# A change to a kernel

A Trainium2 kernel in raw Bass. Each change is traced through the code before it is run; then its result is given, and at the end why.

## The inputs

From the reference program:

~~~python
kernel_name = 'mk_vit_tower_d1_tok_img1024_r4_d0eb12'
~~~

The reference program's inputs, by name, type and shape:

~~~text
x: float32 [8, 3, 256, 256]
L0_tok_scharr: float32 [2, 1, 3, 3]
L0_attn_Wq: float32 [256, 256]
L0_attn_bq: float32 [256]
L0_attn_Wk: float32 [256, 256]
L0_attn_bk: float32 [256]
L0_attn_Wv: float32 [256, 256]
L0_attn_bv: float32 [256]
L0_attn_Wp: float32 [16, 16]
L0_ffn_ln_gamma: float32 [256]
L0_ffn_ln_beta: float32 [256]
L0_ffn_fc1_q: int32 [256, 1024]
L0_ffn_fc1_scales: float32 [2, 1024]
L0_ffn_fc1_bias: float32 [1024]
L0_ffn_fc2_q: int32 [1024, 256]
L0_ffn_fc2_scales: float32 [8, 256]
L0_ffn_fc2_bias: float32 [256]
~~~

## The kernel

This version passes the check below. Parts that the changes do not touch are left out, as marked.

~~~python
import concourse.bass as bass
from concourse import mybir
from contextlib import ExitStack
def vit_tower_kernel(nc, x, scharr, Wq, bq, Wk, bk, Wv, bv, Wp, ln_gamma, ln_beta,
                     fc1_q, fc1_scales, fc1_bias, fc2_q, fc2_scales, fc2_bias, out):
    fp32 = mybir.dt.float32
    fp32r = mybir.dt.float32r
    i32 = mybir.dt.int32
    ALU = mybir.AluOpType
    ACT = mybir.ActivationFunctionType
    AX = mybir.AxisListType
    P = 128
    B, C, N, E = x.shape
    NT = N // P
    KE = E // P
    D = Wp.shape[0]
    HEADS = E // D
    HPT = P // D
    F = fc1_q.shape[1]
    FT = F // P
    PAIRS = B // 2
    COLS = 2 * N
    EPS = 1e-5
    GRAY = (0.2989, 0.587, 0.114)
    Q_SCALE = float(D) ** -0.5
    SPLIT = 3 * D
    HALF = P // 2
    NCOL = HALF + SPLIT
    UNITS = HEADS // 2
    VW = D + 1
    OROWS = 32
    SLOTS = B * UNITS
    AHEAD = 10
    GROUPS = B * 4
    XBUF = 4
    PBUF = 11
    OBUF = 6
# ... lines 38 to 46 left out
    ident = at("ident", 16, [P, P], fp32)
# ... lines 48 to 72 left out
    negrow = at("negrow", 18.75, [NCOL, 2, N], fp32r)
    b2 = at("b2", 20.75, [P, E], fp32)
    att = at("att", 21.75, [P, 2, E], fp32)
    negmax = at("negmax", 23.75, [P, 2, UNITS, 2, NT], fp32)
    recip = at("recip", 24, [P, 2, HEADS], fp32)
    negsplit = at("negsplit", 24.125, [P, NT, NCOL], fp32)
    vals = at("vals", 25, [P, B, NT, HEADS * VW + 16], fp32)
# ... lines 80 to 84 left out
    halo = at("halo", 89.25, [96, B, E], fp32r)
# ... lines 86 to 97 left out
    qs = at("qs", 143, [P, 2, UNITS, COLS], fp32r)
    ks = at("ks", 175, [P, 2, UNITS, COLS], fp32r)
    halo_x = at("halo_x", 143, [32, B, E], fp32)
# ... lines 101 to 109 left out
    wp_rep = at("wp_rep", 172.5, [P, D], fp32)
    probs = at("probs", 43, [P, PBUF, NT * N], fp32)
    otr_b = at("otr_b", 65, [P, 2, N], fp32)
    otr_a = at("otr_a", 139, [P, 4, N], fp32)
# ... lines 114 to 131 left out
    def otr_of(G):
        r = G % OBUF
        return otr_a[:, r] if r < 4 else otr_b[:, r - 4]
    ctx = ExitStack()
    with ctx:
        def sem(name):
            return ctx.enter_context(nc.semaphore(name))
        bank = [ctx.enter_context(nc.psum_tensor(f"bank{r}", [P, COLS], fp32)) for r in range(8)]
        p2 = bank[3:7]
        av = bank[7]
# ... lines 142 to 181 left out
        s_store = [sem(f"qk_stored{i}") for i in range(4)]
        s_load = [[sem(f"qk_loaded{r}{m}") for m in range(KE)] for r in range(2)]
        s_ent = sem("ring_filled")
        s_done = sem("ring_freed")
        s_neg = sem("neg_rows_copied")
        s_split = sem("neg_max_split")
        s_p2 = sem("p2_scores")
# ... lines 189 to 194 stand in the diff
        s_w2s = sem("w2_scaled")
        s_w2r = sem("w2_ready")
        s_b2 = sem("b2_halved")
        s_bn = sem("statistics2")
        s_mv2 = sem("moments2")
        s_n3 = sem("n3_ready")
        s_nt = sem("nt_ready")
# ... lines 202 to 210 left out
        turns = []
        for p in range(-1, PAIRS):
            if p + 1 < PAIRS:
                turns.extend(("tok", p + 1, i) for i in range(2 if p >= 0 else 4))
            if p >= 0:
                if p + 1 < PAIRS:
                    turns.extend(("xt", p, kf) for kf in range(KE))
                    turns.extend(("tok", p + 1, i) for i in (2, 3))
                for i in range(6):
                    turns.append(("qkv", p, i))
                    if (p, i) == XT_LAST:
                        turns.extend(("xt", p + 1, kf) for kf in range(KE))
        turn = {key: n for n, key in enumerate(turns)}
        last_turns = [[key for key in turns if turn[key] % 4 == r][-1] for r in range(4)]
# ... lines 225 to 230 left out
            n = turn[key]
            if n >= 4:
                eng.wait_ge(s_free[n % 4], n // 4)
        def wait_read(eng, key):
            n = turn[key]
            eng.wait_ge(s_free[n % 4], n // 4 + 1)
        def filled(key):
# ... lines 238 to 265 stand in the diff
            if neg_after(s):
                entries.append(("neg",) + neg_after(s))
            if out_after(s):
                entries.append(("out",) + out_after(s))
            if s in N3_AT:
                entries.append(("n3",) + N3_AT[s])
        for p in range(1, PAIRS):
            entries.extend(("n3", p, kf) for kf in range(KE))
        entry = {key: n for n, key in enumerate(entries)}
        assert len(entry) == len(entries)
        drained = {key: n for n, key in enumerate(key for key in entries if key[0] != "neg")}
        ebank, before, held = {}, {}, {}
# ... lines 278 to 284 stand in the diff
            held[r] = key
        in_b = [[key for key in entries if ebank[key] == r and not (key[0] == "n3" and key[1] >= 1)][-1] for r in range(3)]
        def entry_bank(key):
            return bank[ebank[key]]
        def wait_entry(eng, key):
            eng.wait_ge(s_ent, entry[key] + 1)
        def wait_drained(eng, key):
            if key[0] == "neg":
# ... lines 293 to 302 stand in the diff
        block = ctx.enter_context(nc.Block())
        @block.sync
        def _(eng):
            def load_x(b):
                if b >= XBUF:
                    eng.wait_ge(s_gray, b - XBUF + 1)
                eng.dma_start(xr[:, b % XBUF], x[b].rearrange("c (t p) w -> p c t w", p=P)).then_inc(s_x[b % XBUF], 16)
            def store_qk(p, i):
                op, m = QKV[i]
                wait_read(eng, ("qkv", p, i))
                for part, src in enumerate((qk_h, qk_l)):
                    eng.dma_start(qk_dram[p, op, part, m * P:(m + 1) * P, :], src[:, i, :].bitcast(fp32)).then_inc(s_store[i], 16)
            def load_qk(p, m, k):
# ... lines 316 to 320 left out
                src = qk_dram[p, op, part, m * P:(m + 1) * P, :].rearrange("(u v d) t -> v d u t", v=2, d=D)[v]
# ... lines 322 to 325 left out
            def load_ffn(layer, part):
                q, sc, tiles = ((fc1_q, fc1_scales, KE), (fc2_q, fc2_scales, FT))[layer]
                lo, hi = (part % 2) * tiles // 2, (part % 2 + 1) * tiles // 2
                n = KE * F // tiles
                if part < 2:
                    src = q.rearrange("(k p) n -> p k n", p=P)[:, lo:hi]
                    eng.dma_start(wraw[:, lo * n:hi * n].rearrange("p (k n) -> p k n", k=hi - lo), src).then_inc(s_wraw, 16)
                else:
                    src = sc[lo:hi].rearrange("(a g) n -> a (g n)", a=1).broadcast_to([P, (hi - lo) * n])
                    eng.dma_start(wscale[:, lo * n:hi * n], src).then_inc(s_wraw, 16)
            eng.dma_start(s_all[:], scharr.rearrange("k o a b -> o (k a b)").broadcast_to([P, 18])).then_inc(s_scharr, 16)
# ... lines 337 to 340 left out
            eng.dma_start(wp_rep[:], Wp.unsqueeze(0).broadcast_to([HPT, D, D])).then_inc(s_wpd, 16)
# ... lines 342 to 346 left out
            for t in range(NT):
                eng.dma_start(bv2[:, t, :], bv.rearrange("(a n) -> a n", a=1).broadcast_to([P, E])).then_inc(s_wld, 16)
            for dst, src in ((gamma, ln_gamma), (beta, ln_beta), (b1col, fc1_bias)):
                eng.dma_start(dst[:], src.rearrange("(m p) -> p m", p=P), allow_slow_non_contiguous=True).then_inc(s_small, 16)
            eng.dma_start(b2[:], fc2_bias.rearrange("(a n) -> a n", a=1).broadcast_to([P, E])).then_inc(s_small, 16)
            for b in range(4, B):
# ... lines 353 to 363 left out
            eng.wait_ge(s_glp, B - 2)
# ... lines 365 to 376 left out
            wait_filled(eng, ("qkv", PAIRS - 1, 0))
            for i in range(2):
                eng.wait_ge(s_store[i], 32 * PAIRS)
            for part in range(4):
                load_ffn(0, part)
            for s in range(SLOTS):
                for p in (2, 3):
                    first = UNITS * (2 * p - 3) + 4
                    for m in range(KE):
                        k = s - first - 4 * m
                        if 0 <= k < 4:
                            if k == 0:
                                stored(p, m)
# ... lines 390 to 401 stand in the diff
                    eng.wait_ge(s_osb, 4 * p + j + 1)
                    eng.dma_start(out[2 * p + b, h * P:(h + 1) * P, :], osb[:, h, b * E:(b + 1) * E]).then_inc(s_out[h], 16)
            for r in range(2):
                eng.wait_ge(s_out[r], 32 * PAIRS)
        @block.gpsimd
        def _(eng):
            chain = [0]
            def link(ins):
                chain[0] += 1
                ins.then_inc(s_pl, 1)
                eng.wait_ge(s_pl, chain[0])
            eng.memset(ident[:], 0.0).then_inc(s_zero, 1)
# ... lines 414 to 418 left out
            eng.affine_select(out=ident[:], in_=ident[:], compare_op=ALU.not_equal, fill=1.0,
# ... lines 420 to 432 left out
            for dy in range(3):
                for dx in range(3):
                    w = s_all[:, 9 + 3 * dy + dx:9 + 3 * dy + dx + 1]
                    dst = bandp[:, dy - 1, dx] if dy else band1[:, dx]
                    ins = eng.tensor_scalar(dst, masks[:, dy], w, 0.5, ALU.mult, ALU.mult)
# ... lines 438 to 440 left out
            eng.memset(vals[:, :, :, 0:HEADS * VW].rearrange("p b t (h v) -> p (b t) h v", v=VW)[:, :, :, D:VW], 1.0).then_inc(s_zero, 1)
            eng.memset(vals[:].rearrange("p b t n -> p (b t) n")[:, :, HEADS * VW:], 0.0).then_inc(s_zero, 1)
            eng.wait_ge(s_wpd, 48)
            diag = wp_diag[:].rearrange("p (h e) -> p h e", e=D)
            link(eng.affine_select(out=diag, in_=wp_rep[:].unsqueeze(1).broadcast_to([P, HPT, D]), compare_op=ALU.is_ge, fill=0.0,
                                   base=0, pattern=[[-D, HPT], [0, D]], channel_multiplier=1))
            eng.affine_select(out=diag, in_=diag, compare_op=ALU.is_ge, fill=0.0,
                              base=D - 1, pattern=[[D, HPT], [0, D]], channel_multiplier=-1).then_inc(s_diag, 1)
            def gray_low(b):
                p = b // 2
                eng.wait_ge(s_grayh, b + 1)
                if p >= 2:
                    wait_filled(eng, ("tok", p - 2, 3))
                eng.tensor_tensor(gray_l[:, p % 2, :, b % 2, 1:E + 1], gray[:, b % 2],
                                  gray_h[:, p % 2, :, b % 2, 1:E + 1].bitcast(fp32), ALU.subtract).then_inc(s_glp, 1)
            def tok_rstd(p, t):
                js = slice(2 * t, 2 * t + 2)
                eng.wait_ge(s_mv, NT * p + t + 1)
                link(eng.tensor_scalar(vareps[:, js], mv[:, js, 1], EPS, 1.0, ALU.add, ALU.mult))
                eng.tensor_tensor(rstd[:, js], vareps[:, js], mhalf[:, js], ALU.pow).then_inc(s_rstd, 1)
            def split_max(b, half):
                u = 2 * b + half
                wait_drained(eng, ("head", UNITS * b + 4 * half + 3, 1))
                if u >= 1:
                    wait_entry(eng, ("neg", (u - 1) // 2, (u - 1) % 2))
                src = negmax[:, b % 2, half * 4:(half + 1) * 4].rearrange("p u v t -> p v t u")
                hi, lo = ([negsplit[:, :, HALF * v + 4 * part:HALF * v + 4 * part + 4] for v in range(2)] for part in range(2))
                for v in range(2):
                    ins = eng.tensor_scalar(hi[v].bitcast(fp32r), src[:, v], 1.0, 0.0, ALU.mult, ALU.add)
                link(ins)
                for v in range(2):
                    ins = eng.tensor_tensor(lo[v], src[:, v], hi[v], ALU.subtract)
# ... lines 473 to 479 stand in the diff
                var = mv[:, :, 1]
                if i == 0:
                    eng.wait_ge(s_mv2, p + 1)
                    link(eng.tensor_scalar(vareps[:], var, EPS, 1.0, ALU.add, ALU.mult))
                    link(eng.tensor_tensor(rstd[:], vareps[:], mhalf[:], ALU.pow))
                elif i == 1:
                    link(eng.tensor_tensor(share[:], rstd[:], rstd[:], ALU.mult))
                    link(eng.tensor_tensor(share[:], share[:], var, ALU.mult))
                    link(eng.tensor_scalar(share[:], share[:], EPS, 1.0, ALU.add, ALU.mult))
                elif i == 2:
                    link(eng.tensor_tensor(rstd2[:], share[:], mhalf[:], ALU.pow))
                elif i == 3:
                    eng.tensor_tensor(rboth[:], rstd[:], rstd2[:], ALU.mult)
                    eng.tensor_scalar(rplus[:, p], rstd[:], 1.0, 1.0, ALU.add, ALU.mult)
                    link(eng.tensor_scalar(nmean[:], mv[:, :, 0], -1.0, 0.0, ALU.mult, ALU.add))
                    link(eng.tensor_tensor(nshift[:, p], nmean[:], rstd[:], ALU.mult))
                else:
                    for j in (2 * i - 8, 2 * i - 7):
                        ins = eng.tensor_scalar(n3[p][:, j // 2, j % 2, :], hid[:, p, j // 2, j % 2, :], nmean[:, j:j + 1], rboth[:, j:j + 1],
                                                ALU.add, ALU.mult)
                    if i == 4:
                        link(ins)
                    else:
                        ins.then_inc(s_n3, 1)
                        eng.wait_ge(s_n3, p + 1)
            def residual(p, j):
                h = hid[:, p, j // 2, j % 2, :]
                link(eng.tensor_scalar(h, h, rplus[:, p, j:j + 1], nshift[:, p, j:j + 1], ALU.mult, ALU.add))
                eng.tensor_tensor(h, h, b2[:], ALU.add).then_inc(s_res, 1)
            def w1_step(i):
                k, i = i // 6, i % 6
                cols = slice(k * F, (k + 1) * F)
                full = w1full[:, cols]
                if i == 0:
# ... lines 514 to 517 left out
                    link(eng.tensor_scalar(full, wraw[:, cols], -128.0, 1.0, ALU.add, ALU.mult))
                elif i in (1, 2):
                    h = slice((i - 1) * F // 2, i * F // 2)
                    ins = eng.tensor_tensor(full[:, h], full[:, h], wscale[:, cols][:, h], ALU.mult)
# ... lines 522 to 526 left out
                elif i == 3:
                    link(eng.tensor_scalar(w1_h[:, k], full, 1.0, 0.0, ALU.mult, ALU.add))
                else:
                    h = slice((i - 4) * F // 2, (i - 3) * F // 2)
                    eng.tensor_tensor(w1_l[:, k, h], full[:, h], w1_h[:, k, h].bitcast(fp32), ALU.subtract).then_inc(s_w1r, 1)
            def w2_step(i):
                k, i = i // 6, i % 6
                cols = slice(k * F, (k + 1) * F)
                full = wraw[:, cols].bitcast(fp32)
                w2h, w2l = (w[:].rearrange("p f e -> p (f e)")[:, cols] for w in (w2_h, w2_l))
                if i == 0:
                    eng.wait_ge(s_wraw, 16 * 8)
                    link(eng.tensor_scalar(full, wraw[:, cols], -128.0, 0.5, ALU.add, ALU.mult))
                elif i in (1, 2):
                    h = slice((i - 1) * F // 2, i * F // 2)
                    link(eng.tensor_tensor(full[:, h], full[:, h], wscale[:, cols][:, h], ALU.mult))
                elif i == 3:
                    link(eng.tensor_scalar(w2h, full, 1.0, 0.0, ALU.mult, ALU.add))
                else:
                    h = slice((i - 4) * F // 2, (i - 3) * F // 2)
                    eng.tensor_tensor(w2l[:, h], full[:, h], w2h[:, h].bitcast(fp32), ALU.subtract).then_inc(s_w2r, 1)
# ... lines 548 to 553 left out
            gray_low(4)
            gray_low(5)
            tok_rstd(2, 0)
            tok_rstd(2, 1)
            gray_low(6)
            gray_low(7)
            tok_rstd(3, 0)
# ... lines 561 to 573 stand in the diff
                    eng.wait_ge(s_small, 16 * 4)
                    link(eng.tensor_scalar(b2[:], b2[:], 0.5, 0.0, ALU.mult, ALU.add))
                if s in spare:
# ... lines 577 to 588 stand in the diff
            for p in range(PAIRS):
                for j in range(4):
                    residual(p, j)
                if p + 2 < PAIRS:
                    for i in range(6):
                        normalise(p + 2, i)
        @block.vector
        def _(eng):
            chain = [0]
            def link(ins):
                chain[0] += 1
                ins.then_inc(s_dv, 1)
                eng.wait_ge(s_dv, chain[0])
# ... lines 602 to 609 left out
            for dy in range(3):
                for dx in range(3):
                    w = s_all[:, 3 * dy + dx:3 * dy + dx + 1]
                    if dy == 0:
                        ins = eng.tensor_scalar(band[:, dx], masks[:, dy], w, None, ALU.mult)
                    else:
                        ins = eng.scalar_tensor_tensor(out=band[:, dx], in0=masks[:, dy], scalar=w,
                                                       in1=band[:, dx], op0=ALU.mult, op1=ALU.add)
                link(ins)
            link(eng.tensor_scalar(band_h[:, 0], band[:], 0.5, None, ALU.mult))
            eng.scalar_tensor_tensor(out=band_l[:, 0].rearrange("p d j -> p (d j)"), in0=band[:].rearrange("p d j -> p (d j)"),
                                     scalar=0.5, in1=band_h[:, 0].rearrange("p d j -> p (d j)").bitcast(fp32),
                                     op0=ALU.mult, op1=ALU.subtract).then_inc(s_band, 1)
            def gray_add(b):
                g = gray[:, b % 2]
                eng.wait_ge(s_gray0, b + 1)
                link(eng.scalar_tensor_tensor(out=g, in0=xr[:, b % XBUF, 1], scalar=GRAY[1], in1=g, op0=ALU.mult, op1=ALU.add))
                eng.scalar_tensor_tensor(out=g, in0=xr[:, b % XBUF, 2], scalar=GRAY[2], in1=g, op0=ALU.mult, op1=ALU.add).then_inc(s_gray, 1)
# ... lines 628 to 636 left out
            for t in range(NT):
                dy = 2 if t == 0 else 0
                ins = eng.tensor_tensor(halo_p[:, t], halo_m[:, t].unsqueeze(1).broadcast_to([P, 2, 3]),
                                        s_all[:].rearrange("p (k a) -> p k a", k=2)[:, :, 3 * dy:3 * dy + 3], ALU.mult)
            link(ins)
            link(eng.tensor_reduce(halo_w[:], halo_p[:].rearrange("p t k x -> p (t k) x"), AX.X, ALU.add))
            link(eng.tensor_scalar(halo_wh[:], halo_w[:], 0.5, None, ALU.mult))
            link(eng.scalar_tensor_tensor(out=halo_wl[:], in0=halo_w[:], scalar=0.5, in1=halo_wh[:].bitcast(fp32),
                                          op0=ALU.mult, op1=ALU.subtract))
# ... lines 646 to 656 left out
            link(eng.tensor_reduce(picked[:], ident[:].rearrange("p (v c r u) -> p u v c r", v=2, c=8, r=2)[:, :, :, 0], AX.XY, ALU.add))
# ... lines 658 to 667 left out
            halo_low(slice(0, 2), 1)
            gray_add(2)
            gray_add(3)
            halo_low(slice(2, B), 2)
# ... lines 672 to 674 left out
            def weights(op):
# ... lines 676 to 678 left out
                cols = slice(op * E, (op + 1) * E)
                link(eng.tensor_scalar(wqk_h[:, :, cols], folded, scale, None, ALU.mult))
                eng.scalar_tensor_tensor(out=wqk_l[:, :, cols], in0=folded, scalar=scale, in1=wqk_h[:, :, cols].bitcast(fp32),
                                         op0=ALU.mult, op1=ALU.subtract).then_inc(s_wready, 1)
                eng.wait_ge(s_fold, 3)
                eng.tensor_scalar(qk_bias[:, op], bank[0][:, KE * op:KE * (op + 1)], scale, None, ALU.mult).then_inc(s_wready, 1)
            def edges(p, t):
                wait_read(eng, ("tok", p, 2 * t))
                wait_read(eng, ("tok", p, 2 * t + 1))
# ... lines 688 to 699 left out
            def tok_normalise(p, t):
# ... lines 701 to 703 left out
                for j in (2 * t, 2 * t + 1):
                    ins = eng.tensor_scalar(xn[:, j // 2, j % 2, :], hid[:, p, j // 2, j % 2, :], mv[:, j, 0:1], rstd[:, j:j + 1],
                                            ALU.subtract, ALU.mult)
# ... lines 707 to 712 left out
            def qkv_out(p, i):
                key = ("qkv", p, i)
                if QKV[i] is None:
                    b = 2 * p + i - 4
                    wait_filled(eng, key)
                    for t in range(NT):
                        dst = vals[:, b, t, 0:HEADS * VW].rearrange("p (h v) -> p h v", v=VW)[:, :, 0:D]
                        src = turn_bank(key)[:, t * E:(t + 1) * E].rearrange("p (h d) -> p h d", d=D)
                        ins = eng.tensor_tensor(dst, src, bv2[:, t].rearrange("p (h d) -> p h d", d=D), ALU.add)
# ... lines 722 to 729 left out
            def largest(k):
                b, u = k // UNITS, k % UNITS
                if b >= 2 and u % 4 == 0:
                    eng.wait_ge(s_split, 2 * (b - 2) + u // 4 + 1)
                for v in range(2):
                    key = ("head", k, v)
                    wait_entry(eng, key)
                    eng.tensor_reduce(negmax[:, b % 2, u, v], entry_bank(key)[:, :].rearrange("p (t k) -> p t k", t=NT),
                                      AX.X, ALU.max, negate=True).then_inc(s_done, 1)
            def scale_out(b, t):
                u = NT * b + t
                key = ("out", b, t)
                wait_entry(eng, key)
                v = entry_bank(key)[:, :].rearrange("p (h r) -> p h r", r=OROWS)
                link(eng.reciprocal(recip[:, t], v[:, :, D]))
                if u >= 2:
# ... lines 746 to 754 stand in the diff
                    eng.wait_ge(s_h2, 2 * NT * (p + 1))
                    if p >= 1:
                        eng.wait_ge(s_mv2, p)
                    eng.bn_stats(stats[:, j, :], hid[:, p, j // 2, j % 2, :]).then_inc(s_bn, 1)
                else:
                    eng.wait_ge(s_bn, 4 * (p + 1))
                    if p >= 1:
# ... lines 762 to 765 left out
            def nt_parts(p, kf):
# ... lines 767 to 777 left out
                eng.tensor_scalar(ntf[:, kf], entry_bank(key)[:, :], gamma[:, kf:kf + 1], beta[:, kf:kf + 1], ALU.mult, ALU.add).then_inc(s_done, 1)
# ... lines 779 to 797 left out
            tok_normalise(0, 1)
            for op in range(2):
                weights(op)
            for p in range(PAIRS):
                more = p + 1 < PAIRS
                if more:
                    edges(p + 1, 0)
# ... lines 805 to 815 stand in the diff
                    if i == 0 and p + 2 < PAIRS:
# ... lines 817 to 824 stand in the diff
            for s in range(END):
                if s + AHEAD < SLOTS:
# ... lines 827 to 832 stand in the diff
                    if first <= s < first + 5:
                        moments2(p, s - first)
                if s in N3_AT:
                    nt_parts(*N3_AT[s])
            for n in range(PAIRS * FT):
                y_low(n)
                for p in range(2, PAIRS):
# ... lines 840 to 849 left out
        def _(eng):
# ... lines 851 to 860 left out
            def gray_scale(b):
# ... lines 862 to 864 left out
                elif b >= 4:
                    eng.wait_ge(s_glp, b - 3)
                eng.activation(gray[:, b % 2], xr[:, b % XBUF, 0], ACT.Copy, scale=GRAY[0]).then_inc(s_gray0, 1)
            def gray_high(b):
                p = b // 2
                eng.wait_ge(s_gray, b + 1)
                if p >= 2:
                    wait_filled(eng, ("tok", p - 2, 3))
# ... lines 873 to 876 left out
            def edge(p, i):
                key = ("tok", p, i)
# ... lines 879 to 887 left out
            def xt_high(p, kf):
                key = ("xt", p, kf)
                wait_filled(eng, key)
                if p == PAIRS - 1:
                    wait_filled(eng, ("tok", p, 3))
                elif p >= 1:
                    wait_filled(eng, ("qkv", p - 1, 5))
                eng.activation(norms_of(p)[0][:, kf], turn_bank(key)[:, :], ACT.Copy).then_inc(s_hi, 1)
            def qk_high(p, i):
                op, m = QKV[i]
                key = ("qkv", p, i)
# ... lines 899 to 902 left out
            def exp_head(n):
                eng.wait_ge(s_p2, n // 2 + 1)
                if n == 0:
                    eng.wait_ge(s_gray, B)
                if n >= PBUF:
                    eng.wait_ge(s_av, (n - PBUF) // 4 + 1)
                eng.activation(probs[:, n % PBUF], p2[n % 4][:, :], ACT.Exp).then_inc(s_exp, 1)
            def neg_rows(b, half):
                key = ("neg", b, half)
                wait_entry(eng, key)
                if b >= 1:
                    eng.wait_ge(s_p2, UNITS * (b - 1) + 4 * (half + 1))
                eng.activation(negrow[:, half], entry_bank(key)[0:NCOL, 0:N], ACT.Copy).then_inc(s_neg, 1)
            def copy_av(G):
# ... lines 917 to 924 stand in the diff
                src = bank[F1_BANKS[n % 3]][:, :]
                eng.wait_ge(s_f1, n + 1)
                if p >= 2:
                    eng.wait_ge(s_f2, 4 * (p - 1))
                eng.activation(y_h[:, p % 2, f], src, ACT.Silu, bias=b1col[:, f:f + 1])
                if n >= 2:
                    eng.wait_ge(s_y, n - 1)
# ... lines 932 to 937 left out
            halo_high(slice(0, 2))
# ... lines 939 to 943 left out
            halo_high(slice(2, B))
# ... lines 945 to 950 left out
            for p in range(PAIRS):
# ... lines 952 to 957 left out
                if p + 2 < PAIRS:
                    gray_scale(2 * p + 4)
                if more:
                    edge(p + 1, 2)
                    edge(p + 1, 3)
                if p + 2 < PAIRS:
                    gray_high(2 * p + 4)
# ... lines 965 to 976 stand in the diff
                if s % 2 == 1 and 3 <= s < SLOTS - 1:
                    copy_av((s - 3) // 2)
                if neg_after(s):
                    neg_rows(*neg_after(s))
            eng.activation(unused[:], ident[:, 0:1], ACT.Silu)
            eng.wait_ge(s_small, 16 * 4)
            for n in range(PAIRS * FT):
                silu(n)
        @block.tensor
        def _(eng):
# ... lines 987 to 991 left out
            def tok(p, i):
                t, k = i // 2, i % 2
                key = ("tok", p, i)
                wait_freed(eng, key)
                if p == 0 and i == 1:
                    eng.wait_ge(s_band1, 1)
                if i == 0:
                    if p == 0:
                        eng.wait_ge(s_glv, 2)
                    else:
                        eng.wait_ge(s_glp, 2 * p)
                dst = turn_bank(key)[:, :].rearrange("p (b e) -> p b e", b=2)
                product(dst, [((band_h[:, k, dx], band_l[:, k, dx]),
                               (gray_h[:, p % 2, t, :, dx:dx + E], gray_l[:, p % 2, t, :, dx:dx + E])) for dx in range(3)], more_after=True)
                if p == 0 and i == 0:
                    eng.wait_ge(s_halo_b, 1)
                    eng.wait_ge(s_halo_l, 1)
                if p == 1 and i == 0:
                    eng.wait_ge(s_halo_l, 2)
                eng.matmul(dst, halo_b[:, t, k], halo[:, 2 * p:2 * p + 2, :], start=False, stop=True).then_inc(filled(key), 1)
            def keep_busy(n):
                for i in range(n):
                    eng.transpose(bank[7][:, 0:P], ident[:], ident[:])
            def xt(p, kf):
# ... lines 1016 to 1019 left out
                for b in range(2):
                    for t in range(NT):
                        c = (NT * b + t) * P
                        ins = eng.transpose(turn_bank(key)[:, c:c + P], xn[:, t, b, kf * P:(kf + 1) * P], ident[:])
                ins.then_inc(filled(key), 1)
            def qkv(p, i):
                key = ("qkv", p, i)
# ... lines 1027 to 1031 left out
                if QKV[i] is None:
# ... lines 1033 to 1039 left out
                    op, m = QKV[i]
                    c = op * E + m * P
                    ins = product(turn_bank(key)[:, :], [((wqk_h[:, kf, c:c + P], wqk_l[:, kf, c:c + P]), (xh[:, kf], xl[:, kf]))
                                                         for kf in range(KE)])
                ins.then_inc(filled(key), 1)
            def scores_by_query(k):
                b, u = k // UNITS, k % UNITS
# ... lines 1047 to 1054 stand in the diff
                        ins = eng.matmul(entry_bank(("head", k, v))[:, t * N:(t + 1) * N], qs[rows, r, u, c + t * P:c + (t + 1) * P],
                                         ks[rows, r, u, c:c + N], start=True, stop=True)
                        if t == NT - 1:
                            ins.then_inc(s_ent, 1)
            def scores_by_key(s):
                b, u = s // UNITS, s % UNITS
                r, c = (b // 2) % 2, (b % 2) * N
# ... lines 1062 to 1067 stand in the diff
                    for q in ((0,), (1, 2))[s]:
                        wait_read(eng, last_turns[q])
                if n >= 4:
                    eng.wait_ge(s_exp, n - 2)
                for v in range(2):
                    rows = slice(HALF * v, HALF * v + SPLIT)
                    eng.matmul(p2[(n + v) % 4][:, :].rearrange("p (t n) -> p t n", t=NT), pick[rows, u % 4:u % 4 + 1].broadcast_to([SPLIT, P]),
                               negrow[rows, u // 4].unsqueeze(1).broadcast_to([SPLIT, NT, N]), start=True, stop=False)
                for t in range(NT):
                    for v in range(2):
                        rows = slice(HALF * v, HALF * v + SPLIT)
                        ins = eng.matmul(p2[(n + v) % 4][:, t * N:(t + 1) * N], ks[rows, r, u, c + t * P:c + (t + 1) * P],
                                         qs[rows, r, u, c:c + N], start=False, stop=t == NT - 1)
                ins.then_inc(s_p2, 1)
# ... lines 1082 to 1088 stand in the diff
                        for i in (4, 5):
                            wait_read(eng, ("qkv", PAIRS - 1, i))
                    else:
                        eng.wait_ge(s_ot, G)
                for j in range(4):
                    h = 4 * g + j
                    ins = eng.matmul(av[OROWS * j:OROWS * (j + 1), 0:N], vals[:, b, t, h * VW:h * VW + OROWS],
                                     probs[:, (4 * G + j) % PBUF, t * N:(t + 1) * N], start=t == 0, stop=t == NT - 1)
                if t == NT - 1:
                    ins.then_inc(s_av, 1)
            def neg(b, half):
                key = ("neg", b, half)
                wait_room(eng, key)
                eng.wait_ge(s_split, 2 * b + half + 1)
# ... lines 1103 to 1108 stand in the diff
                eng.wait_ge(s_ot, 4 * (b + 1))
                for g in range(4):
                    ins = eng.transpose(entry_bank(key)[:, g * P:(g + 1) * P], otr_of(4 * b + g)[:, t * P:(t + 1) * P], ident[:])
                ins.then_inc(s_ent, 1)
            def n3_transposed(p, kf):
                key = ("n3", p, kf)
                wait_room(eng, key)
                eng.wait_ge(s_n3, p + 1)
                for j in range(4):
                    ins = eng.transpose(entry_bank(key)[:, j * P:(j + 1) * P], n3[p][:, j // 2, j % 2, kf * P:(kf + 1) * P], ident[:])
                ins.then_inc(s_ent, 1)
            def fc1(n, ks_=range(KE)):
                p, f = n // FT, n % FT
                r = F1_BANKS[n % 3]
                if ks_[0] == 0:
# ... lines 1124 to 1127 left out
                    elif n == 2:
                        eng.wait_ge(s_exp, 2 * SLOTS)
# ... lines 1130 to 1138 left out
            def fc2(p, f, js=range(4)):
                eng.wait_ge(s_y, FT * p + f + 1)
                if f == 0 and p == 0:
                    eng.wait_ge(s_w2r, 4)
                    eng.wait_ge(s_exp, B * HEADS)
                    eng.wait_ge(s_ot, GROUPS)
                for j in js:
                    if f == 0 and p >= 1:
                        eng.wait_ge(s_osb, 4 * (p - 1) + j + 1)
                    rows = slice(j * P, (j + 1) * P)
# ... lines 1149 to 1154 left out
            for op in range(2):
                for m in range(KE):
                    for kf in range(KE):
                        c = (m * KE + kf) * P
                        ins = eng.transpose(bank[op][:, c:c + P], wsrc[:, op, kf, m * P:(m + 1) * P], ident[:])
# ... lines 1160 to 1162 left out
            for i in range(4):
                tok(0, i)
# ... lines 1165 to 1167 left out
                for kf in range(KE):
                    for m in range(KE):
                        c = (m * KE + kf) * P
                        ins = eng.matmul(bank[2 + op][:, kf * E + m * P:kf * E + (m + 1) * P], wtr[:, op, c:c + P], wp_diag[:],
                                         start=True, stop=True)
                ins.then_inc(s_fold, 1)
            for op in range(2):
# ... lines 1175 to 1197 stand in the diff
            for s in range(END):
                if s % 2 == 0 and s + AHEAD < SLOTS:
                    scores_by_query(s + AHEAD)
                if s < SLOTS:
                    scores_by_key(s)
                if s % 2 == 1 and s + AHEAD < SLOTS:
                    scores_by_query(s + AHEAD)
# ... lines 1205 to 1210 stand in the diff
                if neg_after(s):
                    neg(*neg_after(s))
                if out_after(s):
                    out_rows(*out_after(s))
                if s in N3_AT:
                    n3_transposed(*N3_AT[s])
                if s in F1_AT:
# ... lines 1218 to 1233 left out
def kernel(**inputs):
# ... lines 1235 to 1240 left out
    for name in _INS:
        a = _np.ascontiguousarray(inputs[name])
        arrays[f"in_{name}"] = a
        args.append(nc.dram_tensor(f"in_{name}", a.shape, _mybir.dt.from_np(a.dtype), kind="ExternalInput").ap())
    args.append(nc.dram_tensor("out_0", (8, 256, 256), _mybir.dt.float32, kind="ExternalOutput").ap())
# ... lines 1246 to 1248 left out
~~~

## The check

Each version is built for the chip and then run in the instruction-level simulator with its race detector on. The run must end, and the outputs must be finite and agree with the reference within bounds. A version can fail by a data race, a semaphore race, a deadlock, NaN or inf, wrong values, a read of memory that it has not written, or a refusal by the build. The simulator fills memory that was never written with NaN and refuses most reads of bytes that still belong to an earlier tile.

## Change 1, to the kernel above

~~~diff
--- before.py
+++ after.py
@@ -189,6 +189,7 @@
         s_exp = sem("exps")
         s_av = sem("av_groups")
         s_ot = sem("av_copied")
+        s_half = sem("out_halves_scaled")
         s_h2 = sem("attention_added")
         s_w1f = sem("w1_full")
         s_w1r = sem("w1_ready")
@@ -238,28 +239,34 @@
             return s_fill[turn[key] % 4]
         def freed(key):
             return s_free[turn[key] % 4]
-        HEAD_AT = {(2, 0): 0, (2, 1): 1, (2, 2): 2, (2, 3): 3, (2, 4): 4, (2, 5): 5, (3, 0): 6, (3, 1): 7, (3, 3): 8, (3, 4): 9}
-        NEG_AT = {(3, 1): 0, (3, 3): 1}
+        HEAD_AT = {("tok", 3, 1): 0, ("tok", 3, 3): 1, ("qkv", 2, 0): 2, ("qkv", 2, 2): 3, ("qkv", 2, 3): 4, ("qkv", 2, 5): 5,
+                   ("qkv", 3, 0): 6, ("qkv", 3, 1): 7, ("qkv", 3, 3): 8, ("qkv", 3, 4): 9}
+        NEG_AT = {("qkv", 2, 5): 0, ("qkv", 3, 4): 1}
         def neg_after(s):
             b, i = s // UNITS, s % UNITS
             if i in (3, 7) and b + 1 < B:
                 return (b + 1, i // 4)
+        def half_at(s):
+            b, i = s // UNITS - 1, s % UNITS
+            if 0 <= b < B - 1 and i % 2 == 1:
+                return 4 * b + i // 2
+        def halves_before(s):
+            return sum(1 for q in range(s) if half_at(q) is not None)
         def out_after(s):
-            b, i = s // UNITS - 1, s % UNITS
-            if b >= 0 and i in ((3, 5) if b < B - 1 else (3, 4)):
-                return (b, i // 4 if b == B - 1 else (i - 3) // 2)
+            if s in (SLOTS + 3, SLOTS + 4):
+                return (B - 1, s - SLOTS - 3)
         END = SLOTS + 5
         N3_AT = {SLOTS - 9: (0, 0), SLOTS - 7: (0, 1)}
         F1_AT = {SLOTS + (-5, -3, -1, 0, 2, 3)[i]: (i // KE, i % KE) for i in range(6)}
         entries = []
         def head_entries(k):
             entries.extend(("head", k, v) for v in range(2))
-        for p in range(PAIRS):
-            for i in range(6):
-                if (p, i) in NEG_AT:
-                    entries.append(("neg", 0, NEG_AT[p, i]))
-                if (p, i) in HEAD_AT:
-                    head_entries(HEAD_AT[p, i])
+        for key in turns:
+            if key in NEG_AT:
+                entries.append(("neg", 0, NEG_AT[key]))
+            if key in HEAD_AT:
+                head_entries(HEAD_AT[key])
+        in_a = len(entries)
         for s in range(END):
             if s + AHEAD < SLOTS:
                 head_entries(s + AHEAD)
@@ -278,7 +285,7 @@
         wide = max(n for n, key in enumerate(entries) if key[0] == "head") + 1
         for n, key in enumerate(entries):
             if n < wide:
-                r = n % 3
+                r = n % 4 if n < in_a else n % 3
             else:
                 r = 1 if key == ("n3", 0, 1) else 0
             ebank[key], before[key] = r, held.get(r)
@@ -293,10 +300,13 @@
                 eng.wait_ge(s_neg, 2 * key[1] + key[2] + 1)
             else:
                 eng.wait_ge(s_done, drained[key] + 1)
-        def wait_room(eng, key):
-            if before[key]:
-                wait_drained(eng, before[key])
-        LN_AT = (SLOTS - 24, SLOTS - 10)
+        def wait_room(eng, *keys):
+            used = sorted((before[key] for key in keys if before[key]), key=lambda key: entry[key])
+            for kind in (True, False):
+                last = [key for key in used if (key[0] == "neg") == kind][-1:]
+                if last:
+                    wait_drained(eng, last[0])
+        LN_AT = (SLOTS - 32, SLOTS - 10)
         F1_BANKS = (2, 1, 3)
         N3_MADE = {FT * (p - 1) + kf: (p, kf) for p in range(1, PAIRS) for kf in range(KE)}
         N3_READ = {n + 2: key for n, key in N3_MADE.items()}
@@ -390,12 +400,12 @@
                             eng.wait_ge(s_p2, max(s, UNITS * (2 * p - 3) + 4 * (m + 1)))
                             for i in range(3 * k, 3 * k + 3):
                                 load_qk(p, m, i)
-                if s in (23, 24):
-                    if s == 23:
+                if s in (19, 20):
+                    if s == 19:
                         eng.wait_ge(s_w1f, 2)
                     eng.wait_ge(s_p2, s)
-                    load_ffn(1, 2 * s - 46)
-                    load_ffn(1, 2 * s - 45)
+                    load_ffn(1, 2 * s - 38)
+                    load_ffn(1, 2 * s - 37)
             for p in range(PAIRS):
                 for j in range(4):
                     h, b = j // 2, j % 2
@@ -473,7 +483,10 @@
                 ins.then_inc(s_split, 1)
             def add_attention(b, t):
                 u = NT * b + t
-                wait_drained(eng, ("out", b, t))
+                if b < B - 1:
+                    eng.wait_ge(s_half, 4 * b + 2 * t + 2)
+                else:
+                    wait_drained(eng, ("out", b, t))
                 h = hid[:, b // 2, t, b % 2, :]
                 eng.tensor_tensor(h, h, att[:, u % 2, :], ALU.add).then_inc(s_h2, 1)
             def normalise(p, i):
@@ -561,13 +574,15 @@
             tok_rstd(3, 1)
             split_max(0, 0)
             split_max(0, 1)
-            spare = [s for s in range(8, SLOTS - 8) if s % 8 in (0, 2, 3, 6, 7)]
+            spare = [s for s in range(6, SLOTS - 8) if s % 8 in (0, 2, 3, 4, 6, 7)]
             for s in range(END):
                 b = s // UNITS
                 if s % UNITS == 1 and b + 1 < B:
                     split_max(b + 1, 0)
                 if s % UNITS == 5 and b + 1 < B:
                     split_max(b + 1, 1)
+                if half_at(s) is not None and half_at(s) % 2 == 1:
+                    add_attention(b - 1, half_at(s) // 2 % 2)
                 if out_after(s):
                     add_attention(*out_after(s))
                 if s == 9:
@@ -577,12 +592,10 @@
                     n = spare.index(s)
                     if n < 12:
                         w1_step(n)
-                    elif n < 24:
-                        w2_step(n - 12)
-                    elif n < 29:
-                        normalise(0, n - 24)
-                        if n == 28:
-                            normalise(0, 5)
+                    elif 15 <= n < 27:
+                        w2_step(n - 15)
+                    elif 27 <= n < 33:
+                        normalise(0, n - 27)
                 if SLOTS - 5 <= s < SLOTS - 2:
                     for i in range(2):
                         normalise(1, 2 * (s - SLOTS + 5) + i)
@@ -746,9 +759,18 @@
                     eng.wait_ge(s_h2, u - 1)
                 eng.tensor_tensor(att[:, u % 2, :].rearrange("p (h d) -> p h d", d=D), v[:, :, 0:D],
                                   recip[:, t].unsqueeze(2).broadcast_to([P, HEADS, D]), ALU.mult).then_inc(s_done, 1)
+            def scale_half(s, n):
+                u, g = n // 2, n % 2
+                eng.wait_ge(s_ot, (s - 3) // 2 + 1)
+                v = av[:, N:].rearrange("p (h r) -> p h r", r=OROWS)
+                half = slice(g * UNITS, (g + 1) * UNITS)
+                link(eng.reciprocal(recip[:, u % 2, half], v[:, :, D]))
+                if u >= 2:
+                    eng.wait_ge(s_h2, u - 1)
+                eng.tensor_tensor(att[:, u % 2, :].rearrange("p (h d) -> p h d", d=D)[:, half], v[:, :, 0:D],
+                                  recip[:, u % 2, half].unsqueeze(2).broadcast_to([P, UNITS, D]), ALU.mult).then_inc(s_half, 1)
             def copy_av(G):
                 eng.wait_ge(s_av, G + 1)
-                wait_entry(eng, ("out", (G - OBUF) // 4, NT - 1))
                 eng.tensor_copy(otr_of(G), av[:, 0:N]).then_inc(s_ot, 1)
             def moments2(p, j):
                 if j < 4:
@@ -805,11 +827,17 @@
                 if more:
                     for kf in range(KE):
                         xt_low(p, kf)
+                    for i in range(2):
+                        if ("tok", p + 1, i) in HEAD_AT:
+                            largest(HEAD_AT["tok", p + 1, i])
                     tok_moments(p + 1, 0)
                     if p + 2 < PAIRS:
                         gray_add(2 * p + 4)
                     edges(p + 1, 1)
                     tok_moments(p + 1, 1)
+                    for i in (2, 3):
+                        if ("tok", p + 1, i) in HEAD_AT:
+                            largest(HEAD_AT["tok", p + 1, i])
                     tok_normalise(p + 1, 0)
                 for i in range(6):
                     qkv_out(p, i)
@@ -817,8 +845,8 @@
                         gray_add(2 * p + 5)
                     if i == 0 and more:
                         tok_normalise(p + 1, 1)
-                    if (p, i) in HEAD_AT:
-                        largest(HEAD_AT[p, i])
+                    if ("qkv", p, i) in HEAD_AT:
+                        largest(HEAD_AT["qkv", p, i])
                     if (p, i) == XT_LAST:
                         for kf in range(KE):
                             xt_low(p + 1, kf)
@@ -827,6 +855,8 @@
                     largest(s + AHEAD)
                 if s in (SLOTS - 1, SLOTS + 1):
                     copy_av((s - 3) // 2)
+                if half_at(s) is not None:
+                    scale_half(s, half_at(s))
                 if out_after(s):
                     scale_out(*out_after(s))
                 for p, first in enumerate(LN_AT):
@@ -917,8 +947,6 @@
                 eng.wait_ge(s_av, G + 1)
                 if G == 0:
                     wait_read(eng, ("qkv", PAIRS - 1, 5))
-                if G >= OBUF:
-                    wait_entry(eng, ("out", (G - OBUF) // 4, NT - 1))
                 eng.activation(otr_of(G), av[:, 0:N], ACT.Copy).then_inc(s_ot, 1)
             def silu(n):
                 p, f = n // FT, n % FT
@@ -965,12 +993,13 @@
                     gray_scale(2 * p + 5)
                 if p == 0:
                     eng.wait_ge(s_wready, 5)
+                if p == PAIRS - 1:
+                    neg_rows(0, 0)
                 for i in range(4):
                     qk_high(p, i)
                     if i == 1 and p + 2 < PAIRS:
                         gray_high(2 * p + 5)
-                    if (p, i) in NEG_AT:
-                        neg_rows(0, NEG_AT[p, i])
+            neg_rows(0, 1)
             for s in range(SLOTS):
                 exp_head(2 * s)
                 exp_head(2 * s + 1)
@@ -1047,8 +1076,7 @@
                 r, c = (b // 2) % 2, (b % 2) * N
                 if b % 2 == 0 and u % 4 == 0:
                     eng.wait_ge(s_load[r][u // 4], 16 * 12 * (b // 4 + 1))
-                for v in range(2):
-                    wait_room(eng, ("head", k, v))
+                wait_room(eng, ("head", k, 0), ("head", k, 1))
                 for t in range(NT):
                     for v in range(2):
                         rows = slice(HALF * v, HALF * v + SPLIT)
@@ -1062,6 +1090,7 @@
                 n = 2 * s
                 if s == 0:
                     eng.wait_ge(s_pick, 1)
+                    wait_drained(eng, [key for key in entries[:in_a] if ebank[key] == 3][-1])
                 if u % 4 == 0:
                     wait_drained(eng, ("neg", b, u // 4))
                 if s < 2:
@@ -1082,7 +1111,11 @@
             def attend(G, t):
                 b, g = G // 4, G % 4
                 if t == 0:
-                    eng.wait_ge(s_exp, 4 * (G + 1))
+                    s = 2 * G + 3
+                    if s >= SLOTS:
+                        eng.wait_ge(s_exp, 4 * (G + 1))
+                    if halves_before(s) and half_at(s) is None:
+                        eng.wait_ge(s_half, halves_before(s))
                     if G == 0:
                         eng.wait_ge(s_zero, 4)
                         wait_read(eng, last_turns[3])
@@ -1103,6 +1136,13 @@
                 for t in range(NT):
                     ins = eng.transpose(entry_bank(key)[0:NCOL, t * P:(t + 1) * P], negsplit[:, t], ident[:])
                 ins.then_inc(s_ent, 1)
+            def out_half(s, n):
+                b, t, g = n // 4, n // 2 % 2, n % 2
+                eng.wait_ge(s_ot, (s - 3) // 2)
+                if n >= 1:
+                    eng.wait_ge(s_half, n)
+                for i in range(2):
+                    eng.transpose(av[:, N + i * P:N + (i + 1) * P], otr_of(4 * b + 2 * g + i)[:, t * P:(t + 1) * P], ident[:])
             def out_rows(b, t):
                 key = ("out", b, t)
                 wait_room(eng, key)
@@ -1175,23 +1215,27 @@
                 for m in range(KE):
                     ins = eng.matmul(bank[0][:, KE * op + m:KE * op + m + 1], wp_diag[:], qk_bcol[:, op, m:m + 1], start=True, stop=True)
             ins.then_inc(s_fold, 1)
+            def behind(*key):
+                if key in NEG_AT:
+                    neg(0, NEG_AT[key])
+                if key in HEAD_AT:
+                    scores_by_query(HEAD_AT[key])
             for p in range(PAIRS):
                 more = p + 1 < PAIRS
                 if more:
-                    tok(p + 1, 0)
-                    tok(p + 1, 1)
+                    for i in range(2):
+                        tok(p + 1, i)
+                        behind("tok", p + 1, i)
                     for kf in range(KE):
                         xt(p, kf)
-                    tok(p + 1, 2)
-                    tok(p + 1, 3)
+                    for i in (2, 3):
+                        tok(p + 1, i)
+                        behind("tok", p + 1, i)
                 if p == 0:
                     eng.wait_ge(s_wready, 5)
                 for i in range(6):
                     qkv(p, i)
-                    if (p, i) in NEG_AT:
-                        neg(0, NEG_AT[p, i])
-                    if (p, i) in HEAD_AT:
-                        scores_by_query(HEAD_AT[p, i])
+                    behind("qkv", p, i)
                     if (p, i) == XT_LAST:
                         for kf in range(KE):
                             xt(p + 1, kf)
@@ -1205,6 +1249,8 @@
                 if s == 1:
                     wait_read(eng, last_turns[3])
                     keep_busy(8)
+                if half_at(s) is not None:
+                    out_half(s, half_at(s))
                 if s % 2 == 1 and 0 <= s - 3 < 2 * GROUPS:
                     for t in range(NT):
                         attend((s - 3) // 2, t)
~~~

### Trace

1. Hunks in order.
 - New semaphore `s_half`.
 - `HEAD_AT`/`NEG_AT` rekeyed by turn, `half_at`/`halves_before` added, "out" entries kept only for b=7, entries built by walking `turns`, `in_a` added.
 - The ring uses four banks (0..3) for n < `in_a`. `wait_room` takes several keys. `LN_AT` first value goes from 40 to 32.
 - Sync: layer-1 FFN loads at s=19, 20.
 - GpSimd: `add_attention` waits `s_half`, and the `spare` schedule shifts.
 - Vector: `scale_half` reads `av[:, N:]`, `copy_av` loses its entry wait, `largest` moves to tok turns.
 - Scalar: `copy_av` loses its entry wait, `neg_rows` moves.
 - Tensor: paired room wait, bank 3 wait at s=0, `attend` waits, `out_half`, `behind`.

2. Constants. E=N=256. OROWS=32 with eight heads per 256 columns, SPLIT=3D and VW=D+1 fit D=16. So HEADS=16, UNITS=8, SLOTS=64, PAIRS=4, GROUPS=32, COLS=512 (one full bank).

3. Phase A ring. Entries: h0 0,1; h1 2,3; h2 4,5; h3 6,7; h4 8,9; neg0 10; h5 11,12; h6 13,14; h7 15,16; h8 17,18; neg1 19; h9 20,21; so `in_a`=22. PE calls `behind` right after each tok or qkv turn, neg before head, the same order as the entries. Vector drains h0 after `xt_low(2)`, h1 after `tok_moments(3,1)`, the rest in qkv order. `s_done` is raised by Vector alone, and that order equals `drained`.

4. Is bank 3 free in phase A? `p2 = bank[3:7]`. `scores_by_key(0)` writes banks 3 and 4 and waits only for last turn class 0; s=1 writes 5 and 6 and waits classes 1, 2; `av` (bank 7) waits class 3. This fits turn banks 4..7. Bank 3 earlier held the fold of op 1, read by `weights(1)`; PE waits `s_wready` 5 at p=0, long before entry 3. At s=0 the last bank-3 entry is neg1 (n=19), and the added `wait_drained` demands `s_neg` >= 2. Its predecessor h7 (n=15) was drained by neg1's room wait. Closed.

5. Switch from modulo 4 to modulo 3. n=22 takes bank 1, `before` = n=21; n=23 takes bank 2, `before` = n=18; n=24 takes bank 0, `before` = n=20. `held` carries these, so no entry of banks 0 to 2 goes unguarded at the switch. `wait_room` waits for the latest neg and the latest non-neg; `s_neg` (Scalar only) and `s_done` (Vector only) are each monotone in queue order, so the latest covers the earlier. The two keys of a head never precede one another in a bank.

6. Does phase A lock up? h6's second half (n=14, bank 2) needs neg0 copied. Scalar does `neg_rows(0, 0)` at p=3 before `qk_high(3,0)`, and PE issued neg0 behind qkv(2,5), earlier. PE's neg0 needs `split_max(0,0)`, which needs `largest(3)` at qkv(2,2): earlier. neg1 behind qkv(3,4) needs `largest(7)` at qkv(3,1): earlier. `neg_rows(0, 1)` after the pair loop waits only for neg1's entry, and PE s=0 waits for it. No cycle.

7. h0 now runs behind tok(3,1) and waits `s_load[0][0]`. Sync's loads of pair 0 stand in omitted lines near `eng.wait_ge(s_glp, B - 2)`. That value, 6, is the same one tok(3,0) awaits (`2 * p`), so this gate opens before h0. Whether a store of pair 2 precedes those loads is not printed; this remains an open risk, not a finding.

8. `half_at`: s=9→0, 11→1, 13→2, 15→3, 17→4, ..., 63→27; none from 64. `out_half(9, 0)` waits `s_ot` >= 3, so groups 0..2 are copied; it transposes groups 0, 1. `out_half(11, 1)` waits 4 and reads groups 2, 3. s=13 reads 0, 1 for t=1; s=15 reads 2, 3. At s=63: `s_ot` >= 30, groups 26, 27. All are copied before being read.

9. Can `otr` slots be overwritten early, since both `copy_av` lost their wait? Group 6 reuses slot 0 (group 0, last read at s=13); its copy needs `s_av` >= 7, raised by attend(6) at s=15. The Trainium skill's TensorE page says matmuls start and complete in program order, so the s=13 transposes are finished. Group 8 over group 2: last read s=15, attend at s=19. Group 30 over 24: last read s=61, attend at s=63. The last batch, groups 28..31, uses slots 4, 5, 0, 1. Closed.

10. Bank 7 is now shared by PE, Scalar and Vector, and the skill's PSUM page makes any two engines on one bank and quadrant collide, disjoint columns included. Trip s=9: `out_half` writes, attend(3) writes, Scalar copies after `s_av` >= 4, Vector waits `s_ot` >= (9-3)//2+1 = 4 and reads. At s=11 PE waits `s_ot` >= 4 and `s_half` >= 1 before writing. Scalar's next copy needs attend(4), behind that wait. Middle, s=17: n=4, `halves_before`=4, PE waits 4. End, s=65: no half, `halves_before(65)`=28, attend waits 28. Vector's own copies at 63 and 65 are in its queue order. `keep_busy` touches bank 7 at s=1 only. All orderings hold.

11. Accumulation bits: `start=t == 0` clears bank bits, and the transposes may too, but `out_half` stands before both attend halves, never between t=0 and t=1. Clearing leaves the data in `av[:, N:]`. Sound.

12. Removed `s_exp` wait: at s=2G+3 < 64, `scores_by_key(s)` already waited `s_exp` >= 2s-2 = 4G+4, precisely 4(G+1). G=31 runs at s=65 and keeps the explicit wait.

13. `scale_half`: v is [P, 8, 32]; groups 2g and 2g+1 are heads 8g..8g+7, matching `half`. Each instruction has one PSUM tensor input, legal on Vector, and `link` covers `recip` read-after-write. `att[:, u % 2]` is reused after `s_h2` >= u-1. GpSimd adds u after `s_half` >= 2u+2 (s=11: 2; s=63: 28), reading SBUF only. b=7 keeps `s_done`.

14. Loop deadlock? Vector at s=9 does `largest(19)` before `scale_half`, which needs attend(3) and Scalar's copy at s=9. From Vector, PE at s=10 needs only `largest(19)`. `scale_half(17)` needs `s_h2` >= 1 from GpSimd s=11. Sync at s=19 issues the last pair-2 load first, then waits `s_w1f` 2, met if each k's step 2 raises it (s=8 and s=16; the incrementing line is omitted). Parts are 2s-38: 0..3. No cycle.

15. GpSimd schedule: `spare` index 0 is s=6, 11 is s=20, 15 is s=26, 26 is s=40, 27..32 are s=42..48. All 12 + 12 + 6 steps are kept. `moments2(0)` at s=32..36 needs `s_h2` 4, made at s=23; `moments2(1)` at 54 comes after `normalise(0, 5)` at 48. s=6 carries the same preceding GpSimd wait (s=5, head 15) as s=8 did. n3[0] is now written at s=47/48 instead of 54; its address is omitted, so an overlay with a live buffer cannot be checked.

16. Late banks: out(7,t) and n3 use bank 0 or 1 with `before`, and `in_b` is recomputed from the new entries.

17. No fault was found. The riskiest access is Vector reading `av[:, N:]` in the bank that PE and Scalar use. It is closed by `eng.wait_ge(s_ot, (s - 3) // 2 + 1)` on one side and the `s_half` waits in `out_half` and `attend` on the other. What remains is omitted text: the load order for h0 and the overlay of `n3[0]`. Forecast: it passes.

Verdict before the run: it passes the check (chance of passing: 77 in 100).

### Result

The version passed the check. It also gave the right result on a Trainium2 chip.

## Why change 1 passed

A near version failed with a data race:

~~~text
PsumBankConflict: PSUM bank conflict (core 0): PE WRITE(bank3) and the earlier Activation READ(bank3) both use PSUM bank 3, partitions 0-31, and nothing orders them: the earlier instruction is Activation instruction #71 and engine PE is only synchronized with Activation instructions through #70.
Prior Instruction I-1984 : ACT Activation wait:S[ring_filled]>=20 out=[dt.float32r@negrow_76_set+256:[[512, 112], [1, 256]]] in=[dt.float32@bank3_set:[[512, 112], [1, 256]], 0, 1, 0] func=ActivationFunctionType.Copy  update:S[neg_rows_copied]++1
[cut]
~~~

From that version to this one:

~~~diff
--- before.py
+++ after.py
@@ -1091,4 +1091,5 @@
                 if s == 0:
                     eng.wait_ge(s_pick, 1)
+                    wait_drained(eng, [key for key in entries[:in_a] if ebank[key] == 3][-1])
                 if u % 4 == 0:
                     wait_drained(eng, ("neg", b, u // 4))
~~~

The easiest place to break is the switch of bank 3. While n is below `in_a` (22), `r = n % 4` puts entries 3, 7, 11, 15 and 19 there. Later entries use only banks 0 to 2, so no later `wait_room` guards entry 19, which is `("neg", 0, 1)`. But `p2 = bank[3:7]` makes bank 3 the first target of `scores_by_key(0)`.

At s=0 `wait_drained(eng, ("neg", b, u // 4))` asks only for `s_neg` >= 1, the first copy. The added `wait_drained(eng, [key for key in entries[:in_a] if ebank[key] == 3][-1])` selects entry 19 and asks for 2. Entry 15 was already drained by entry 19's own room wait.

The near version lacks that line. Its message names I-1984, an Activation read of bank3 waiting `ring_filled>=20`, with 112 partitions (NCOL) and output at `negrow` +256. That is `neg_rows(0, 1)` for entry 19. PE was synchronized only through Activation instruction #70, and the read is #71. The PE instruction is not identified; likely it is the first `pick` matmul of `scores_by_key(0)`.

The message supplies the ordering verdict. The Trainium skill's PSUM page supplies the rule: two engines on one bank and quadrant at once collide, even on different columns.

The trace in hindsight. The forecast was right. Step 4 decided it: entry 19 is the last in bank 3, and the added wait demands `s_neg` >= 2. Step 17 ranked bank 7 as riskiest; the near version failed in bank 3, which step 4 had already closed. Recounts agree: `in_a` = 22, halves at s=9 to 63 numbered 0 to 27, `s_exp` 4G+4, spare indices 15 and 26 at s=26 and s=40. Steps 7, 14 and 15 rested partly on left-out lines: the order of the pair-0 loads, the `s_w1f` increment, and the address of `n3[0]`. The pass settles these doubts for the simulator, and the chip run gave the right result.

To carry over. When a PSUM ring is lent an extra bank for one phase, find the last entry placed there and check that the bank's next owner waits for that entry's reader, since the ring's own room waits no longer reach it.
